# A change to a kernel

A Trainium2 kernel in Tile for eight cores. Each change is traced through the code before it is run; then its result is given, and at the end why.

## The inputs

From the reference program:

~~~python
kernel_name = 'mk_seq_preln_d1_jaxref_r4_0dbe1c'
_drawn_inputs = setup_float32
def setup_float32(seed: int=0):
    np.random.seed(seed)
    _w = jnp.asarray
    def _L0_attn_setup():
        import jax, jax.numpy as jnp
        import numpy as np
        import math
        D_MODEL = 256
        NUM_HEADS = 16
        HEAD = D_MODEL // NUM_HEADS
        EPS = 1e-05
        def _layernorm(x, w, b):
            mean = jnp.mean(x, axis=-1, keepdims=True)
            var = jnp.var(x, axis=-1, keepdims=True)
            return (x - mean) * w / jnp.sqrt(var + EPS) + b
        key = jax.random.key(0)
        ks = jax.random.split(key, 5)
        x = jax.random.normal(ks[0], (2, 512, D_MODEL), dtype=jnp.float32)
        wq = jax.random.uniform(ks[1], (NUM_HEADS, D_MODEL, HEAD), dtype=jnp.float32) * 0.02
        wk = jax.random.uniform(ks[2], (NUM_HEADS, D_MODEL, HEAD), dtype=jnp.float32) * 0.02
        wv = jax.random.uniform(ks[3], (NUM_HEADS, D_MODEL, HEAD), dtype=jnp.float32) * 0.02
        wo = jax.random.uniform(ks[4], (D_MODEL, D_MODEL), dtype=jnp.float32) * 0.02
        ln_w = jnp.ones((D_MODEL,), dtype=jnp.float32)
        ln_b = jnp.zeros((D_MODEL,), dtype=jnp.float32)
        return {'x': x, 'ln_w': ln_w, 'ln_b': ln_b, 'wq': wq, 'wk': wk, 'wv': wv, 'wo': wo}
    _L0_attn_in = _L0_attn_setup()
    def _L0_ffn_setup():
        import jax, jax.numpy as jnp
        import numpy as np
        B, T, E, C, H, G = (2, 512, 8, 256, 512, 16)
        key = jax.random.key(0)
        ks = jax.random.split(key, 7)
        return {'hidden_states': jax.random.normal(ks[0], (B, T, C), jnp.float32), 'w_red': jax.random.normal(ks[1], (C, G), jnp.float32) * 0.02, 'wg': jax.random.normal(ks[2], (E, G), jnp.float32), 'W1': jax.random.normal(ks[3], (E, C, H), jnp.float32) * 0.02, 'b1': jax.random.normal(ks[4], (E, H), jnp.float32) * 0.02, 'W2': jax.random.normal(ks[5], (E, H, C), jnp.float32) * 0.02, 'b2': jax.random.normal(ks[6], (E, C), jnp.float32) * 0.02}
    _L0_ffn_in = _L0_ffn_setup()
    _d = {'L0_attn_x': _L0_attn_in['x'], 'L0_attn_ln_w': _L0_attn_in['ln_w'], 'L0_attn_ln_b': _L0_attn_in['ln_b'], 'L0_attn_wq': _L0_attn_in['wq'], 'L0_attn_wk': _L0_attn_in['wk'], 'L0_attn_wv': _L0_attn_in['wv'], 'L0_attn_wo': _L0_attn_in['wo'], 'L0_ffn_w_red': _L0_ffn_in['w_red'], 'L0_ffn_wg': _L0_ffn_in['wg'], 'L0_ffn_W1': _L0_ffn_in['W1'], 'L0_ffn_b1': _L0_ffn_in['b1'], 'L0_ffn_W2': _L0_ffn_in['W2'], 'L0_ffn_b2': _L0_ffn_in['b2']}
    _x0 = _d['L0_attn_x']
    _d['L0_attn_x'] = jax.random.normal(jax.random.fold_in(jax.random.key(0), 1), (8, 1024, 256), dtype=_x0.dtype)
    del _x0
    return _d
def setup_float32(seed=0):
    import zlib
    import numpy as np
    out = dict(_drawn_inputs(seed))
    spreads = {'L0_attn_ln_w': (1.0, 0.6), 'L0_attn_ln_b': (0.0, 0.404)}
    factors = {'L0_attn_wq': 8.0,
     'L0_attn_wk': 8.0,
     'L0_attn_wv': 8.0,
     'L0_attn_wo': 8.0,
     'L0_ffn_w_red': 7.83,
     'L0_ffn_wg': 7.818,
     'L0_ffn_W1': 7.767,
     'L0_ffn_b1': 64.0,
     'L0_ffn_W2': 7.547,
     'L0_ffn_b2': 200.0}
    for name, (base, spread) in spreads.items():
        noise = np.random.default_rng([zlib.crc32(name.encode()), seed]).standard_normal(out[name].shape)
        drawn = base * np.exp(spread * noise) if base else spread * noise
        out[name] = jnp.asarray(drawn.astype(out[name].dtype))
    for name, factor in factors.items():
        out[name] = (out[name] * factor).astype(out[name].dtype)
    return out
def setup_inputs():
    return {k: jnp.asarray(v).astype(jnp.bfloat16) for k, v in setup_float32(0).items()}
~~~

## The kernel

This version passes the check below. Lines that stand in the diff are not repeated here, as marked.

~~~python
import ml_dtypes
import numpy as np
from concourse import mybir
# ... lines 4 to 26 stand in the diff
    x = ins["L0_attn_x"]
    out = outs[0]
    ctab = nc.inline_tensor(_consts(), name="ctab")
    with (
        tc.sbuf_pool(name="const", bufs=1) as cp,
        tc.sbuf_pool(name="work", bufs=2) as wp,
        tc.sbuf_pool(name="prob", bufs=6) as pp,
# ... lines 34 to 389 stand in the diff
~~~

## The check

Each version is built for the chip and then run in the instruction-level simulator with its race detector on. The run must end, and the outputs must be finite and agree with the reference within bounds. A version can fail by a data race, a semaphore race, a deadlock, NaN or inf, wrong values, a read of memory that it has not written, or a refusal by the build. The simulator fills memory that was never written with NaN and refuses most reads of bytes that still belong to an earlier tile. Tile gives a tile its slot at its first write; tiles of one tag take their slots in the order in which the code first writes them, while other ready work may be reordered; a deadlock over slots is found when the kernel is built. The race detector takes semaphore waits and drains, with what follows from them, as order. Queue order serves between TensorE's matmuls and transposes, except in the row-tile case below; on another engine it does not order a compute instruction's write after an earlier compute instruction's read, whatever the distance. It also counts as data races, when nothing orders them, two engines on one PSUM bank and 32-partition quadrant, reads included; two matmuls from different row tiles of one tiling mode into one bank and quadrant; and two Pool instructions in which different Q7 cores both read or both write the same 16 partitions, the cores being counted from each operand's start partition. A wait on an engine's compute instruction covers its earlier compute instructions. Most reads of SBUF or PSUM bytes last written under another tensor's name are refused, padding included.

## Change 1, to the kernel above

~~~diff
--- before.py
+++ after.py
@@ -4,23 +4,29 @@
 F32 = mybir.dt.float32
 BF = mybir.dt.bfloat16
 U32 = mybir.dt.uint32
+I32 = mybir.dt.int32
 U16 = mybir.dt.uint16
 ACT = mybir.ActivationFunctionType
 ALU = mybir.AluOpType
 AX = mybir.AxisListType
+ENG = mybir.EngineType
 NT = 8
 SHIFT = 55.0
-BATCHES = [[0, 1], [2, 3], [4, 5], [6], [7]]
-GROUPS = [[0, 1, 2, 3], [4, 5, 6], [7]]
+GROUPS = [[0, 1, 2, 3, 4], [5, 6, 7]]
+SENDS = [[0, 1, 2, 3, 4], [5, 6], [7]]
+MAGIC = float(0x5F3759DF)
 def input_shard_spec():
     return {"L0_attn_x": (("core_a", "core_b", "hbm"), None, None)}
 def _consts():
-    c = np.zeros((128, 416), np.float32)
+    c = np.zeros((128, 418), np.float32)
     c[:, 0:128] = np.eye(128)
     c[:, 160:192] = 8.0
+    c[:, 224:256] = 8.0
     for t in range(128):
         c[t, 256 + (127 - t) // 4] = 16.0 ** ((127 - t) % 4)
     c[0, 288:416] = 1.0
+    for p in range(128):
+        c[p, 416 + (p // 16) % 2] = 0.25
     return c.astype(ml_dtypes.bfloat16)
 def kernel(tc, ins, outs):
     nc = tc.nc
@@ -34,356 +40,437 @@
         tc.psum_pool(name="ps_s", bufs=3) as pss,
         tc.psum_pool(name="ps_a", bufs=1) as psa,
         tc.psum_pool(name="ps_m", bufs=1) as psm,
+        tc.manual_schedule(engines={ENG.PE, ENG.Activation, ENG.SP}),
     ):
+        nc.scalar.preload_act_table_set("exp_and_others")
         x_sb = cp.tile([128, NT, 256], BF, name="x_sb")
         xr = x[0].rearrange("(i p) c -> p i c", p=128)
-        nc.sync.dma_start(out=x_sb[:, 0:4, :], in_=xr[:, 0:4, :])
-        ct = cp.tile([128, 416], BF, name="ct")
-        nc.scalar.dma_start(out=ct[:], in_=ctab[:, :])
-        ident, base8, cst, e1 = ct[:, 0:128], ct[:, 128:256], ct[:, 256:288], ct[:, 288:416]
+        ct = cp.tile([128, 418], BF, name="ct")
         lnw = cp.tile([128, 2], BF, name="lnw")
         lnb = cp.tile([128, 2], BF, name="lnb")
-        nc.sync.dma_start(out=lnw[:], in_=ins["L0_attn_ln_w"].rearrange("(k c) -> c k", c=128))
-        nc.scalar.dma_start(out=lnb[:], in_=ins["L0_attn_ln_b"].rearrange("(k c) -> c k", c=128))
-        wqp = cp.tile([128, 2, 16, 32], BF, name="wqp")
-        wkp = cp.tile([128, 2, 16, 32], BF, name="wkp")
+        wq = cp.tile([128, 2, 16, 16], BF, name="wq")
+        wk = cp.tile([128, 2, 16, 16], BF, name="wk")
         wv = cp.tile([128, 2, 16, 16], BF, name="wv")
-        nc.vector.memset(wqp[:], 0.0)
-        nc.vector.memset(wkp[:], 0.0)
-        for kc in range(2):
-            sl = slice(kc * 128, kc * 128 + 128)
-            nc.scalar.dma_start(out=wqp[:, kc, :, 0:16], in_=ins["L0_attn_wq"][:, sl, :].rearrange("h c e -> c h e"))
-            nc.sync.dma_start(out=wkp[:, kc, :, 0:16], in_=ins["L0_attn_wk"][:, sl, :].rearrange("h c e -> c h e"))
-        nc.sync.dma_start(out=x_sb[:, 4:8, :], in_=xr[:, 4:8, :])
-        for kc in range(2):
-            sl = slice(kc * 128, kc * 128 + 128)
-            nc.scalar.dma_start(out=wv[:, kc, :, :], in_=ins["L0_attn_wv"][:, sl, :].rearrange("h c e -> c h e"))
         wo = cp.tile([128, 2, 256], BF, name="wo")
-        nc.sync.dma_start(out=wo[:], in_=ins["L0_attn_wo"].rearrange("(k c) d -> c k d", c=128))
         wred = cp.tile([128, 2, 16], BF, name="wred")
-        nc.sync.dma_start(out=wred[:], in_=ins["L0_ffn_w_red"].rearrange("(k c) g -> c k g", c=128))
         wg = cp.tile([8, 16], BF, name="wg")
-        nc.sync.dma_start(out=wg[:], in_=ins["L0_ffn_wg"][:, :])
         w1s = cp.tile([128, 4, 4, 512], BF, name="w1s")
         w2s = cp.tile([128, 8, 4, 256], BF, name="w2s")
         b1s = cp.tile([128, 4, 512], BF, name="b1s")
         b2s = cp.tile([128, 4, 256], BF, name="b2s")
+        ident, base8, cst, e1 = ct[:, 0:128], ct[:, 128:256], ct[:, 256:288], ct[:, 288:416]
+        def load_heads(dst, src, kc):
+            nc.sync.dma_start(out=dst[:, kc], in_=src[:, kc * 128:kc * 128 + 128, :].rearrange("h c e -> c h e"))
+        nc.sync.dma_start(out=x_sb[:, 0:1, :], in_=xr[:, 0:1, :])
+        nc.sync.dma_start(out=ct[:], in_=ctab[:, :])
+        load_heads(wk, ins["L0_attn_wk"], 0)
+        nc.sync.dma_start(out=lnw[:], in_=ins["L0_attn_ln_w"].rearrange("(k c) -> c k", c=128))
+        nc.sync.dma_start(out=lnb[:], in_=ins["L0_attn_ln_b"].rearrange("(k c) -> c k", c=128))
+        load_heads(wk, ins["L0_attn_wk"], 1)
+        load_heads(wq, ins["L0_attn_wq"], 0)
+        load_heads(wq, ins["L0_attn_wq"], 1)
+        nc.sync.dma_start(out=x_sb[:, 1:4, :], in_=xr[:, 1:4, :])
+        load_heads(wv, ins["L0_attn_wv"], 0)
+        load_heads(wv, ins["L0_attn_wv"], 1)
+        nc.sync.dma_start(out=x_sb[:, 4:8, :], in_=xr[:, 4:8, :])
+        nc.sync.dma_start(out=wo[:], in_=ins["L0_attn_wo"].rearrange("(k c) d -> c k d", c=128))
+        nc.sync.dma_start(out=wred[:], in_=ins["L0_ffn_w_red"].rearrange("(k c) g -> c k g", c=128))
+        nc.sync.dma_start(out=wg[:], in_=ins["L0_ffn_wg"][:, :])
         nc.gpsimd.memset(b1s[:], 0.0)
-        nc.gpsimd.memset(b2s[:], 0.0)
+        for g in range(2):
+            nc.sync.dma_start(out=b1s[32 * g:32 * g + 1], in_=ins["L0_ffn_b1"][4 * g:4 * g + 4, :].unsqueeze(0))
         for g in range(4):
             ps = slice(32 * g, 32 * g + 32)
             e0, kk = 4 * (g % 2), g // 2
             for s in range(4):
                 r0 = 64 * s + 32 * kk
                 nc.sync.dma_start(out=w1s[ps, s], in_=ins["L0_ffn_W1"][e0:e0 + 4, r0:r0 + 32, :].rearrange("e q n -> q e n"))
+        nc.gpsimd.memset(b2s[:], 0.0)
+        for g in range(2):
+            nc.sync.dma_start(out=b2s[32 * g:32 * g + 1], in_=ins["L0_ffn_b2"][4 * g:4 * g + 4, :].unsqueeze(0))
         for g in range(4):
             ps = slice(32 * g, 32 * g + 32)
             e0, kk = 4 * (g % 2), g // 2
             for s in range(8):
                 r0 = 64 * s + 32 * kk
                 nc.sync.dma_start(out=w2s[ps, s], in_=ins["L0_ffn_W2"][e0:e0 + 4, r0:r0 + 32, :].rearrange("e q n -> q e n"))
-        for g in range(2):
-            nc.sync.dma_start(out=b1s[32 * g:32 * g + 1], in_=ins["L0_ffn_b1"][4 * g:4 * g + 4, :].unsqueeze(0))
-            nc.sync.dma_start(out=b2s[32 * g:32 * g + 1], in_=ins["L0_ffn_b2"][4 * g:4 * g + 4, :].unsqueeze(0))
         zeros = cp.tile([128, 272], BF, name="zeros")
         nc.vector.memset(zeros[:], 0.0)
-        eps = cp.tile([128, 1], F32, name="eps")
-        nc.vector.memset(eps[:], 1e-5)
-        nc.scalar.preload_act_table_set("natural_log_exp_and_others")
+        va = cp.tile([128, NT, 16, 17], BF, name="va")
+        nc.gpsimd.memset(va[:, :, :, 16:17], 1.0)
+        zT = [[cp.tile([128, 2, 128], BF, name=f"zT{a}{b}") for b in range(2)] for a in range(2)]
+        gT = [[cp.tile([128, 4, 128], BF, name=f"gT{a}{b}") for b in range(2)] for a in range(2)]
+        for a in range(2):
+            for b in range(2):
+                o = slice(64 - 64 * b, 128 - 64 * b)
+                nc.gpsimd.memset(zT[a][b][o], 0.0)
+                nc.gpsimd.memset(gT[a][b][o], 0.0)
         st = cp.tile([128, NT, 6], F32, name="st")
         mv = cp.tile([128, NT, 2], F32, name="mv")
-        r1 = cp.tile([128, NT], F32, name="r1")
-        r12 = cp.tile([128, NT], F32, name="r12")
-        v2 = cp.tile([128, NT], F32, name="v2")
+        ab = cp.tile([128, 2, NT], F32, name="ab")
+        rr = cp.tile([128, 2, NT], F32, name="rr")
+        r1p = cp.tile([128, NT], F32, name="r1p")
+        m1 = cp.tile([128, NT], F32, name="m1")
         xn = cp.tile([128, NT, 256], BF, name="xn")
         yT = cp.tile([128, 2, NT * 128], BF, name="yT")
         qT = cp.tile([128, 4, NT * 128], BF, name="qT")
-        kT = cp.tile([128, 4, NT * 128], BF, name="kT")
-        va = cp.tile([128, NT, 16, 17], BF, name="va")
-        nc.gpsimd.memset(va[:, :, :, 16:17], 1.0)
+        kT = cp.tile([128, 2, NT * 128], BF, name="kT")
         lnwf = cp.tile([128, 2], F32, name="lnwf")
         lnbf = cp.tile([128, 2], F32, name="lnbf")
-        identf = cp.tile([128, 128], F32, name="identf")
-        def ln_half(hf):
-            ts = slice(4 * hf, 4 * hf + 4)
-            for i in range(4 * hf, 4 * hf + 4):
-                nc.vector.bn_stats(st[:, i, :], x_sb[:, i, :])
-            for i in range(4 * hf, 4 * hf + 4):
-                nc.vector.bn_aggr(mv[:, i, :], st[:, i, :])
-            var = mv[:, ts, 1]
-            nc.scalar.activation(r1[:, ts], var, ACT.Ln, bias=eps[:])
-            nc.scalar.activation(r1[:, ts], r1[:, ts], ACT.Exp, scale=-0.5)
-            nc.vector.tensor_mul(v2[:, ts], var, r1[:, ts])
-            nc.vector.tensor_mul(v2[:, ts], v2[:, ts], r1[:, ts])
-            nc.scalar.activation(r12[:, ts], v2[:, ts], ACT.Ln, bias=eps[:])
-            nc.scalar.activation(r12[:, ts], r12[:, ts], ACT.Exp, scale=-0.5)
-            nc.vector.tensor_mul(r12[:, ts], r12[:, ts], r1[:, ts])
-            for i in range(4 * hf, 4 * hf + 4):
-                nc.vector.tensor_scalar(xn[:, i, :], x_sb[:, i, :], mv[:, i, 0:1], r12[:, i:i + 1], ALU.subtract, ALU.mult)
-        def proj_half(hf, first):
-            for kc in range(2):
-                tp = (pss if first else psm).tile([128, 512], BF, name="tp", tag="s" if first else "misc")
-                for i in range(4):
-                    nc.tensor.transpose(tp[:, i * 128:(i + 1) * 128], xn[:, 4 * hf + i, kc * 128:(kc + 1) * 128], ident)
-                nc.vector.tensor_scalar(yT[:, kc, hf * 512:(hf + 1) * 512], tp[:], lnwf[:, kc:kc + 1], lnbf[:, kc:kc + 1], ALU.mult, ALU.add)
-                yield
-            cs = slice(hf * 512, hf * 512 + 512)
-            for j in range(4):
-                for a, w in ((0, wqp), (1, wkp)):
-                    if first:
-                        p = pss.tile([128, 512], F32, name="pj", tag="s")
-                    else:
-                        p = psm.tile([128, 512], F32, name="pj", tag="misc")
-                    for kc in range(2):
-                        nc.tensor.matmul(p[:], w[:, kc, 4 * j:4 * j + 4, :].rearrange("p a b -> p (a b)"), yT[:, kc, cs], start=kc == 0, stop=kc == 1)
-                    if a == 1:
-                        nc.vector.tensor_copy(kT[:, j, cs], p[:])
-                    elif first:
-                        nc.scalar.activation(qT[:, j, cs], p[:], ACT.Copy, scale=0.25)
-                    else:
-                        nc.vector.tensor_scalar_mul(qT[:, j, cs], p[:], 0.25)
-                    yield
-            for i2 in range(2):
-                if first:
-                    p = pss.tile([128, 2, 256], F32, name="pv", tag="s")
-                else:
-                    p = psm.tile([128, 2, 256], F32, name="pv", tag="misc")
-                for ii in range(2):
-                    i = 4 * hf + 2 * i2 + ii
-                    for kc in range(2):
-                        nc.tensor.matmul(p[:, ii, :], yT[:, kc, i * 128:(i + 1) * 128], wv[:, kc].rearrange("p a b -> p (a b)"), start=kc == 0, stop=kc == 1)
-                i = 4 * hf + 2 * i2
-                nc.vector.tensor_copy(va[:, i:i + 2, :, 0:16], p[:].rearrange("p a (h e) -> p a h e", h=16))
-                yield
+        msk = cp.tile([128, 2], F32, name="msk")
         ghl = cp.tile([128, 2, 16], BF, name="ghl")
-        def gate_weights():
-            nc.gpsimd.tensor_copy(identf[:], ident)
-            wgf = cp.tile([8, 16], F32, name="wgf")
-            wgsq = cp.tile([8, 16], F32, name="wgsq")
-            nc.vector.tensor_copy(wgf[:], wg[:])
-            nc.vector.tensor_mul(wgsq[:], wgf[:], wgf[:])
-            ss = cp.tile([8, 1], F32, name="ss")
-            nc.vector.reduce_sum(ss[:], wgsq[:], axis=AX.X)
-            nc.vector.tensor_scalar_max(ss[:], ss[:], 1e-8)
-            rn = cp.tile([8, 1], F32, name="rn")
-            nc.scalar.activation(rn[:], ss[:], ACT.Ln)
-            nc.scalar.activation(rn[:], rn[:], ACT.Exp, scale=-0.5)
-            wgn = cp.tile([8, 16], F32, name="wgn")
-            nc.vector.tensor_scalar_mul(wgn[:], wgf[:], rn[:])
-            wredf = cp.tile([128, 2, 16], F32, name="wredf")
-            nc.vector.tensor_copy(wredf[:], wred[:])
-            yield
-            gps = psm.tile([128, 512], F32, name="gps", tag="misc")
-            nc.tensor.transpose(gps[0:16, 0:8], wgn[:], identf[0:8, 0:8])
-            for kc in range(2):
-                nc.tensor.transpose(gps[0:16, 128 + kc * 128:256 + kc * 128], wredf[:, kc, :], identf[:])
-            gT = cp.tile([16, 384], F32, name="gT")
-            nc.vector.tensor_copy(gT[:, 0:8], gps[0:16, 0:8])
-            nc.vector.tensor_copy(gT[:, 128:384], gps[0:16, 128:384])
-            yield
-            gp2 = psm.tile([128, 512], F32, name="gp2", tag="misc")
-            for kc in range(2):
-                nc.tensor.matmul(gp2[:, kc * 8:kc * 8 + 8], gT[:, 128 + kc * 128:256 + kc * 128], gT[:, 0:8], start=True, stop=True)
-            gp2v = gp2[:, 0:16].rearrange("p (k e) -> p k e", k=2)
-            nc.vector.tensor_copy(ghl[:, :, 0:8], gp2v)
-            nc.vector.tensor_sub(ghl[:, :, 8:16], gp2v, ghl[:, :, 0:8])
-            yield
-        zT = [cp.tile([128, 2, 4, 128], BF, name=f"zT{a}") for a in range(2)]
-        gTt = [cp.tile([128, 8, 128], BF, name=f"gTt{a}") for a in range(2)]
-        for a in range(2):
-            nc.gpsimd.memset(zT[a][64:128], 0.0)
-            nc.gpsimd.memset(gTt[a][64:128], 0.0)
         tags = cp.tile([128, NT, 32], U16, name="tags")
+        l8 = cp.tile([128, NT, 8], F32, name="l8")
         score = cp.tile([128, NT], F32, name="score")
         x1 = cp.tile([128, NT, 256], F32, name="x1")
         at = cp.tile([128, NT, 256], BF, name="at")
         hs = cp.tile([128, NT, 512], F32, name="hs")
         gs = cp.tile([128, NT, 512], BF, name="gs")
         res = cp.tile([128, NT, 256], BF, name="res")
-        every = [cp.tile([128, 8, len(g), 256], BF, name=f"every{a}") for a, g in enumerate(GROUPS)]
+        every = [cp.tile([128, 8, len(g), 256], BF, name=f"every{a}") for a, g in enumerate(SENDS)]
+        def rsqrt(eng, y, a, t, u):
+            eng.tensor_scalar(y.bitcast(I32), a.bitcast(I32), -0.5, MAGIC, ALU.mult, ALU.add)
+            for _ in range(3):
+                eng.tensor_mul(t, y, y)
+                if eng is nc.vector:
+                    eng.scalar_tensor_tensor(u, a, -0.5, t, ALU.mult, ALU.mult)
+                    eng.scalar_tensor_tensor(y, u, 1.5, y, ALU.add, ALU.mult)
+                else:
+                    eng.tensor_mul(u, a, t)
+                    eng.tensor_scalar(u, u, -0.5, 1.5, ALU.mult, ALU.add)
+                    eng.tensor_mul(y, u, y)
+        def ln(t0, n):
+            ts = slice(t0, t0 + n)
+            for i in range(t0, t0 + n):
+                nc.vector.bn_stats(st[:, i, :], x_sb[:, i, :])
+            for i in range(t0, t0 + n):
+                nc.vector.bn_aggr(mv[:, i, :], st[:, i, :])
+            nc.vector.tensor_scalar_add(ab[:, 0, ts], mv[:, ts, 1], 1e-5)
+            nc.vector.tensor_scalar(ab[:, 1, ts], mv[:, ts, 1], 1.0 + 1e-5, 1e-10, ALU.mult, ALU.add)
+            t = wp.tile([128, 2, n], F32, name=f"lt{n}")
+            u = wp.tile([128, 2, n], F32, name=f"lu{n}")
+            rsqrt(nc.vector, rr[:, :, ts], ab[:, :, ts], t[:], u[:])
+            for i in range(t0, t0 + n):
+                nc.vector.tensor_scalar(xn[:, i, :], x_sb[:, i, :], mv[:, i, 0:1], rr[:, 1, i:i + 1], ALU.subtract, ALU.mult)
+        def base(t0, n):
+            ts = slice(t0, t0 + n)
+            nc.gpsimd.tensor_scalar_add(r1p[:, ts], rr[:, 0, ts], 1.0)
+            nc.gpsimd.tensor_mul(m1[:, ts], mv[:, ts, 0], rr[:, 0, ts])
+            for i in range(t0, t0 + n):
+                nc.gpsimd.tensor_scalar(x1[:, i, :], x_sb[:, i, :], r1p[:, i:i + 1], m1[:, i:i + 1], ALU.mult, ALU.subtract)
+        misc = psm.tile([128, 2, 256], F32, name="misc")
+        turn = [0]
+        def ptile(shape, dt, name, first=False):
+            if first:
+                return pss.tile(shape, dt, name=name, tag="s")
+            v = misc[0:shape[0], turn[0], :]
+            turn[0] ^= 1
+            n = shape[1] * (shape[2] if len(shape) == 3 else 1)
+            if dt == BF:
+                v = v.bitcast(BF)
+            v = v[:, 0:n]
+            if len(shape) == 3:
+                v = v.rearrange("p (a b) -> p a b", a=shape[1])
+            return v
+        def proj(i, first=False):
+            cs = slice(i * 128, i * 128 + 128)
+            tp = ptile([128, 2, 128], BF, "tp", first)
+            for kc in range(2):
+                nc.tensor.transpose(tp[:, kc, :], xn[:, i, kc * 128:(kc + 1) * 128], ident)
+            for kc in range(2):
+                nc.vector.tensor_scalar(yT[:, kc, cs], tp[:, kc, :], lnwf[:, kc:kc + 1], lnbf[:, kc:kc + 1], ALU.mult, ALU.add)
+            yield 2
+            for w, kind in ((wk, 0), (wq, 1)):
+                p = ptile([128, 2, 128], F32, "pj", first)
+                for c in range(2):
+                    for kc in range(2):
+                        nc.tensor.matmul(p[:, c, :], w[:, kc, 8 * c:8 * c + 8, :].rearrange("p a b -> p (a b)"), yT[:, kc, cs], start=kc == 0, stop=kc == 1)
+                if kind == 0:
+                    nc.vector.tensor_copy(kT[:, :, cs], p[:])
+                else:
+                    nc.vector.tensor_mul(
+                        qT[:, :, cs].rearrange("p (c a) t -> p c a t", a=2),
+                        p[:].unsqueeze(2).to_broadcast([128, 2, 2, 128]),
+                        msk[:].unsqueeze(1).unsqueeze(3).to_broadcast([128, 2, 2, 128]))
+                yield 1
+            p = ptile([128, 256], F32, "pv")
+            for kc in range(2):
+                nc.tensor.matmul(p[:], yT[:, kc, cs], wv[:, kc].rearrange("p a b -> p (a b)"), start=kc == 0, stop=kc == 1)
+            nc.vector.tensor_copy(va[:, i, :, 0:16], p[:].rearrange("p (h e) -> p h e", h=16))
+            yield 1
+        def gate_weights():
+            identf = cp.tile([128, 128], F32, name="identf")
+            nc.gpsimd.tensor_copy(identf[:], ident)
+            wgf = cp.tile([8, 16], F32, name="wgf")
+            wgsq = cp.tile([8, 16], F32, name="wgsq")
+            ss = cp.tile([8, 1], F32, name="ss")
+            rn = cp.tile([8, 1], F32, name="rn")
+            t = cp.tile([8, 1], F32, name="gwt")
+            u = cp.tile([8, 1], F32, name="gwu")
+            wgn = cp.tile([8, 16], F32, name="wgn")
+            wredf = cp.tile([128, 2, 16], F32, name="wredf")
+            nc.gpsimd.tensor_copy(wgf[:], wg[:])
+            nc.gpsimd.tensor_mul(wgsq[:], wgf[:], wgf[:])
+            nc.vector.reduce_sum(ss[:], wgsq[:], axis=AX.X)
+            nc.gpsimd.tensor_scalar_max(ss[:], ss[:], 1e-8)
+            rsqrt(nc.gpsimd, rn[:], ss[:], t[:], u[:])
+            nc.gpsimd.tensor_scalar_mul(wgn[:], wgf[:], rn[:])
+            nc.gpsimd.tensor_copy(wredf[:], wred[:])
+            yield 4
+            gps = ptile([16, 256], F32, "gps")
+            for kc in range(2):
+                nc.tensor.transpose(gps[:, kc * 128:128 + kc * 128], wredf[:, kc, :], identf[:])
+            wT = cp.tile([16, 256], F32, name="wT")
+            nc.vector.tensor_copy(wT[:], gps[:])
+            gp1 = ptile([16, 8], F32, "gp1")
+            nc.tensor.transpose(gp1[:], wgn[:], identf[0:8, 0:8])
+            gn = cp.tile([16, 8], F32, name="gn")
+            nc.vector.tensor_copy(gn[:], gp1[:])
+            yield 2
+            gp2 = ptile([128, 2, 8], F32, "gp2")
+            for kc in range(2):
+                nc.tensor.matmul(gp2[:, kc, :], wT[:, kc * 128:128 + kc * 128], gn[:], start=True, stop=True)
+            nc.vector.tensor_copy(ghl[:, :, 0:8], gp2[:])
+            nc.vector.tensor_sub(ghl[:, :, 8:16], gp2[:], ghl[:, :, 0:8])
+            yield 1
         def divide(i, acc):
-            m1 = wp.tile([128, 1], F32, name="m1")
-            r1p = wp.tile([128, 1], F32, name="r1p")
-            av = acc[:, 0:272].rearrange("p (h e) -> p h e", e=17)
+            av = acc[:].rearrange("p (h e) -> p h e", e=17)
             rl = wp.tile([128, 16], F32, name="rl")
             nc.vector.reciprocal(rl[:], av[:, :, 16])
             nc.vector.tensor_mul(at[:, i, :].rearrange("p (h e) -> p h e", h=16), av[:, :, 0:16], rl[:].unsqueeze(2).to_broadcast([128, 16, 16]))
-            nc.vector.tensor_mul(m1[:], mv[:, i, 0:1], r1[:, i:i + 1])
-            nc.vector.tensor_scalar_add(r1p[:], r1[:, i:i + 1], 1.0)
-            nc.vector.tensor_scalar(x1[:, i, :], x_sb[:, i, :], r1p[:], m1[:], ALU.mult, ALU.subtract)
-        def post(bi):
-            tiles = BATCHES[bi]
-            n = len(tiles)
-            t0 = tiles[0]
-            tp = psm.tile([128, 2, 2, 128], BF, name="tpa", tag="misc")
-            for a, i in enumerate(tiles):
-                for kc in range(2):
-                    nc.tensor.transpose(tp[:, a, kc, :], at[:, i, kc * 128:(kc + 1) * 128], ident)
-            aT = wp.tile([128, 2, 2, 128], BF, name="aT")
-            nc.vector.tensor_copy(aT[:, 0:n], tp[:, 0:n])
-            yield
-            ow = psm.tile([128, 2, 256], F32, name="ow", tag="misc")
-            for a in range(n):
-                for kc in range(2):
-                    nc.tensor.matmul(ow[:, a], aT[:, a, kc, :], wo[:, kc, :], start=kc == 0, stop=kc == 1)
-            nc.vector.tensor_add(x1[:, t0:t0 + n, :], ow[:, 0:n], x1[:, t0:t0 + n, :])
-            st2 = wp.tile([128, 2, 6], F32, name="st2")
-            mv2 = wp.tile([128, 2, 2], F32, name="mv2")
-            for a in range(n):
-                nc.vector.bn_stats(st2[:, a], x1[:, t0 + a])
-            for a in range(n):
-                nc.vector.bn_aggr(mv2[:, a], st2[:, a])
-            rs = wp.tile([128, 2], F32, name="rs")
-            nc.scalar.activation(rs[:, 0:n], mv2[:, 0:n, 1], ACT.Ln, bias=eps[:])
-            nc.scalar.activation(rs[:, 0:n], rs[:, 0:n], ACT.Exp, scale=-0.5)
-            z = wp.tile([128, 2, 256], BF, name="z")
-            for a in range(n):
-                nc.vector.tensor_scalar(z[:, a], x1[:, t0 + a], mv2[:, a, 0:1], rs[:, a:a + 1], ALU.subtract, ALU.mult)
-            yield
-            zTb = zT[bi % 2]
-            tp2 = psm.tile([64, 2, 4, 128], BF, name="tpz", tag="misc")
-            for a in range(n):
+        hdone = set()
+        odone = set()
+        def post(i):
+            last = i == NT - 1
+            tp = ptile([128, 2, 128], BF, "tpa")
+            for kc in range(2):
+                nc.tensor.transpose(tp[:, kc, :], at[:, i, kc * 128:(kc + 1) * 128], ident)
+            aT = wp.tile([128, 2, 128], BF, name="aT")
+            nc.vector.tensor_copy(aT[:], tp[:])
+            yield 1
+            ow = ptile([128, 256], F32, "ow")
+            for kc in range(2):
+                nc.tensor.matmul(ow[:], aT[:, kc, :], wo[:, kc, :], start=kc == 0, stop=kc == 1)
+            nc.vector.tensor_add(x1[:, i, :], ow[:], x1[:, i, :])
+            st2 = wp.tile([128, 6], F32, name="st2")
+            mv2 = wp.tile([128, 2], F32, name="mv2")
+            nc.vector.bn_stats(st2[:], x1[:, i, :])
+            nc.vector.bn_aggr(mv2[:], st2[:])
+            rs = wp.tile([128, 4], F32, name="rs")
+            eng = nc.vector if last else nc.gpsimd
+            eng.tensor_scalar_add(rs[:, 0:1], mv2[:, 1:2], 1e-5)
+            rsqrt(eng, rs[:, 1:2], rs[:, 0:1], rs[:, 2:3], rs[:, 3:4])
+            z = wp.tile([128, 256], BF, name="z")
+            nc.vector.tensor_scalar(z[:], x1[:, i, :], mv2[:, 0:1], rs[:, 1:2], ALU.subtract, ALU.mult)
+            yield 4
+            while i >= 2 and i - 2 not in hdone:
+                yield 0
+            ze, zo = zT[i % 2]
+            tp2 = ptile([128, 2, 128], BF, "tpz")
+            for kc in range(2):
+                nc.tensor.transpose(tp2[:, kc, :], z[:, kc * 128:(kc + 1) * 128], ident)
+            nc.vector.tensor_copy(ze[0:64], tp2[0:64])
+            nc.vector.tensor_copy(zo[64:128], tp2[64:128])
+            yield 2
+            lg = ptile([128, 16], F32, "lg")
+            for kc in range(2):
+                for b, zz in enumerate((ze, zo)):
+                    nc.tensor.matmul(lg[:], zz[:, kc, :], ghl[:, kc, :], start=kc + b == 0, stop=kc + b == 2)
+            lo = wp.tile([128, 8], F32, name="lo")
+            nc.vector.tensor_copy(lo[:], lg[:, 8:16])
+            nc.vector.tensor_add(l8[:, i], lg[:, 0:8], lo[:])
+            mx = wp.tile([128, 8], F32, name="mx")
+            ix = wp.tile([128, 8], U32, name="ix")
+            nc.vector.max_with_indices(mx[:], ix[:], l8[:, i])
+            ixf = wp.tile([128, 1], F32, name="ixf")
+            nc.vector.tensor_copy(ixf[:], ix[:, 0:1])
+            tb = wp.tile([128, 128], BF, name="tb")
+            nc.vector.tensor_scalar(tb[:], base8, ixf[:], None, ALU.add)
+            nc.vector.tensor_scalar(l8[:, i], l8[:, i], mx[:, 0:1], None, ALU.subtract)
+            yield 2
+            tg = ptile([128, 32], F32, "tg")
+            nc.tensor.matmul(tg[:], tb[:], cst, start=True, stop=True)
+            nc.vector.tensor_copy(tags[:, i, :], tg[:])
+            yield 1
+            for hf in range(2):
+                hsl = slice(256 * hf, 256 * hf + 256)
+                h = ptile([128, 256], F32, "h")
+                nc.tensor.matmul_sparse(h[:], e1, tags[:, i, :], b1s[:, :, hsl], start=True, stop=False)
                 for s in range(4):
-                    nc.tensor.transpose(tp2[:, a, s, :], z[:, a, s * 64:(s + 1) * 64], ident)
-            nc.vector.tensor_copy(zTb[0:64, 0:n], tp2[:, 0:n])
-            yield
-            lg = psm.tile([128, 2, 16], F32, name="lg", tag="misc")
-            for a in range(n):
-                for s in range(4):
-                    nc.tensor.matmul(lg[:, a], zTb[:, a, s, :], gz[:, s, :], start=s == 0, stop=s == 3)
-            lo = wp.tile([128, 2, 8], F32, name="lo")
-            nc.vector.tensor_copy(lo[:, 0:n], lg[:, 0:n, 8:16])
-            l8 = wp.tile([128, 2, 8], F32, name="l8")
-            nc.vector.tensor_add(l8[:, 0:n], lg[:, 0:n, 0:8], lo[:, 0:n])
-            tb = wp.tile([128, 2, 128], BF, name="tb")
-            for a in range(n):
-                mx = wp.tile([128, 8], F32, name="mx")
-                ix = wp.tile([128, 8], U32, name="ix")
-                nc.vector.max_with_indices(mx[:], ix[:], l8[:, a])
-                ixf = wp.tile([128, 1], F32, name="ixf")
-                nc.vector.tensor_copy(ixf[:], ix[:, 0:1])
-                nc.vector.tensor_scalar(tb[:, a], base8, ixf[:], None, ALU.add)
-                nm = wp.tile([128, 1], F32, name="nm")
-                nc.vector.tensor_scalar_mul(nm[:], mx[:, 0:1], -1.0)
-                e8 = wp.tile([128, 8], F32, name="e8")
-                se = wp.tile([128, 1], F32, name="se")
-                nc.scalar.activation(e8[:], l8[:, a], ACT.Exp, bias=nm[:], accum_out=se[:])
-                nc.vector.reciprocal(score[:, t0 + a:t0 + a + 1], se[:])
-            yield
-            tg = psm.tile([128, 2, 32], F32, name="tg", tag="misc")
-            for a in range(n):
-                nc.tensor.matmul(tg[:, a], tb[:, a], cst, start=True, stop=True)
-            nc.vector.tensor_copy(tags[:, t0:t0 + n, :], tg[:, 0:n])
-            yield
-            for a, i in enumerate(tiles):
-                h = psm.tile([128, 512], F32, name="h", tag="misc")
-                nc.tensor.matmul_sparse(h[:], e1, tags[:, i, :], b1s[:], start=True, stop=False)
-                for s in range(4):
-                    nc.tensor.matmul_sparse(h[:], zTb[:, a, s, :], tags[:, i, :], w1s[:, s], start=False, stop=s == 3)
-                if i == NT - 1:
-                    nc.scalar.activation(gs[:, i, :], h[:], ACT.Gelu)
+                    nc.tensor.matmul_sparse(h[:], zT[i % 2][s % 2][:, s // 2, :], tags[:, i, :], w1s[:, s, :, hsl], start=False, stop=s == 3)
+                if last:
+                    nc.scalar.activation(gs[:, i, hsl], h[:], ACT.Gelu)
                 else:
-                    nc.vector.tensor_copy(hs[:, i, :], h[:])
-                yield
-            for gi, grp in enumerate(GROUPS):
-                if grp[-1] == tiles[-1]:
-                    yield from second(gi)
-        def second(gi):
-            grp = GROUPS[gi]
+                    nc.vector.tensor_copy(hs[:, i, hsl], h[:])
+                yield 1
+            hdone.add(i)
+            if i == GROUPS[0][-1]:
+                gelu_group(0)
+            elif i == NT - 1:
+                scores([i], True)
+                push(second(i))
+        def scores(grp, use_tanh):
             t0, n = grp[0], len(grp)
-            if grp[-1] != NT - 1:
-                nc.scalar.activation(gs[:, t0:t0 + n, :], hs[:, t0:t0 + n, :], ACT.Gelu)
-                yield
-            for i in grp:
-                gt = gTt[i % 2]
-                tp = psm.tile([64, 8, 128], BF, name="tpg", tag="misc")
-                for s in range(8):
-                    nc.tensor.transpose(tp[:, s, :], gs[:, i, s * 64:(s + 1) * 64], ident)
-                nc.vector.tensor_copy(gt[0:64], tp[:])
-                yield
-                o = psm.tile([128, 256], F32, name="o", tag="misc")
-                nc.tensor.matmul_sparse(o[:], e1, tags[:, i, :], b2s[:], start=True, stop=False)
-                for s in range(8):
-                    nc.tensor.matmul_sparse(o[:], gt[:, s, :], tags[:, i, :], w2s[:, s], start=False, stop=s == 7)
-                nc.vector.scalar_tensor_tensor(res[:, i, :], o[:], score[:, i:i + 1], x1[:, i, :], ALU.mult, ALU.add)
-                yield
-            sl = slice(t0, t0 + n)
+            ts = slice(t0, t0 + n)
+            e = wp.tile([128, n, 8], F32, name=f"e{n}")
+            if not use_tanh:
+                nc.scalar.activation(e[:], l8[:, ts], ACT.Exp)
+                se = wp.tile([128, n], F32, name=f"se{n}")
+                nc.vector.reduce_sum(se[:], e[:], axis=AX.X)
+            else:
+                nc.scalar.activation(e[:], l8[:, ts], ACT.Tanh, scale=0.5)
+                nc.vector.tensor_scalar(e[:], e[:], -1.0, 1.0, ALU.mult, ALU.add)
+                nc.vector.reciprocal(e[:], e[:])
+                se = wp.tile([128, n], F32, name=f"se{n}")
+                nc.vector.reduce_sum(se[:], e[:], axis=AX.X)
+                nc.vector.tensor_scalar(se[:], se[:], 2.0, -8.0, ALU.mult, ALU.add)
+            nc.vector.reciprocal(score[:, ts], se[:])
+        def gelu_group(gi):
+            if gi == 0:
+                todo = GROUPS[0]
+                scores(todo, False)
+            else:
+                todo = GROUPS[1][:-1]
+            nc.scalar.preload_act_table_set("gelu_and_others")
+            for i in todo:
+                nc.scalar.activation(gs[:, i, :], hs[:, i, :], ACT.Gelu)
+            if gi == 1:
+                scores(todo, True)
+            if gi == 0:
+                nc.scalar.preload_act_table_set("exp_and_others")
+            for i in todo:
+                push(second(i), 3)
+        def second(i):
+            while i >= 2 and i - 2 not in odone:
+                yield 0
+            ge, go = gT[i % 2]
+            tp = ptile([128, 4, 128], BF, "tpg")
+            for s in range(4):
+                nc.tensor.transpose(tp[:, s, :], gs[:, i, s * 128:(s + 1) * 128], ident)
+            nc.vector.tensor_copy(ge[0:64], tp[0:64])
+            nc.vector.tensor_copy(go[64:128], tp[64:128])
+            yield 2
+            o = ptile([128, 256], F32, "o")
+            nc.tensor.matmul_sparse(o[:], e1, tags[:, i, :], b2s[:], start=True, stop=False)
+            for s in range(8):
+                nc.tensor.matmul_sparse(o[:], gT[i % 2][s % 2][:, s // 2, :], tags[:, i, :], w2s[:, s], start=False, stop=s == 7)
+            nc.vector.scalar_tensor_tensor(res[:, i, :], o[:], score[:, i:i + 1], x1[:, i, :], ALU.mult, ALU.add)
+            odone.add(i)
+            yield 1
+            for gi, grp in enumerate(SENDS):
+                if grp[-1] == i:
+                    send(gi)
+        def send(gi):
+            grp = SENDS[gi]
+            t0, n = grp[0], len(grp)
             ev = every[gi]
             with tc.collective(replica_groups=[list(range(8))], shared_outs=[ev[:]], sems=1) as cc:
                 (recv,) = cc.sems
                 cc.remote_dma_broadcast_einops(
-                    ev[:].rearrange("p r a c -> p r (a c)"), res[:, sl].rearrange("p a c -> p (a c)"), remote_sem=recv, repeat="R p f -> S p R f")
+                    ev[:].rearrange("p r a c -> p r (a c)"), res[:, t0:t0 + n].rearrange("p a c -> p (a c)"), remote_sem=recv, repeat="R p f -> S p R f")
                 cc.wait_inc(recv, 16, acquire=[ev[:]])
             for r in range(8):
-                eng = nc.sync if r % 2 == 0 else nc.scalar
-                eng.dma_start(out=out[r, t0 * 128:(t0 + n) * 128, :].rearrange("(a p) c -> p a c", p=128), in_=ev[:, r])
-            yield
-        gz = cp.tile([128, 4, 16], BF, name="gz")
-        def gate_spread():
-            nc.gpsimd.memset(gz[:], 0.0)
-            for s in range(4):
-                kc, hf = divmod(s, 2)
-                nc.vector.tensor_copy(gz[0:64, s, :], ghl[64 * hf:64 * hf + 64, kc, :])
-            yield
-        fillers = []
+                nc.sync.dma_start(out=out[r, t0 * 128:(t0 + n) * 128, :].rearrange("(a p) c -> p a c", p=128), in_=ev[:, r])
+        slot = [0]
+        queue = []
+        def push(gen, lag=0, front=False):
+            e = [gen, slot[0] + lag]
+            if front:
+                queue.insert(0, e)
+            else:
+                queue.append(e)
+            return e
+        def step(e):
+            try:
+                lag = next(e[0])
+                e[1] = slot[0] + lag
+                return lag > 0
+            except StopIteration:
+                queue.remove(e)
+                return False
         def fill(n):
-            while n > 0 and fillers:
-                try:
-                    next(fillers[0])
-                    n -= 1
-                except StopIteration:
-                    fillers.pop(0)
-        def drain_all():
-            while fillers:
-                fill(100)
-        ln_half(0)
+            for e in list(queue):
+                if n <= 0:
+                    break
+                if e in queue and e[1] <= slot[0]:
+                    if step(e):
+                        n -= 1
+            slot[0] += 1
+        def finish(e):
+            while e in queue:
+                step(e)
+        ln(0, 1)
         nc.vector.tensor_copy(lnwf[:], lnw[:])
         nc.vector.tensor_copy(lnbf[:], lnb[:])
-        for _ in proj_half(0, True):
+        nc.vector.tensor_copy(msk[:], ct[:, 416:418])
+        for _ in proj(0, True):
             pass
-        ln_half(1)
-        fillers.append(proj_half(1, False))
-        fillers.append(gate_weights())
-        fillers.append(gate_spread())
-        pend = []
+        ln(1, 3)
+        base(0, 4)
+        projs = {1: push(proj(1))}
         def pv(item):
             i, tb, Ps, acc, last = item
             for pr in range(2):
                 for gi in range(2):
                     for j in range(4):
-                        hh = 4 * j + 2 * pr + gi
+                        hh = 8 * (j // 2) + 2 * (2 * pr + gi) + j % 2
                         nc.tensor.matmul(acc[:, hh * 17:hh * 17 + 17], Ps[pr][:, gi, j, :], va[:, tb, hh, :], start=False, stop=last, skip_group_check=True)
             if last:
                 divide(i, acc)
-                for bi, tl in enumerate(BATCHES):
-                    if tl[-1] == i:
-                        fillers.append(post(bi))
+                push(post(i), 2)
+        units = []
         for i in range(NT):
-            if i == 4:
-                drain_all() if False else None
             order = [i] + list(range(i))
-            acc = None
             for n, tb in enumerate(order):
-                sps = [pss.tile([128, 2, 4, 128], F32, name=f"sp{pr}", tag="s") for pr in range(2)]
-                for j in range(4):
-                    for g in range(4):
-                        gr = slice(32 * g, 32 * g + 32)
-                        nc.tensor.matmul(sps[g // 2][:, g % 2, j, :], kT[gr, j, tb * 128:(tb + 1) * 128], qT[gr, j, i * 128:(i + 1) * 128], start=True, stop=True)
-                Ps = []
-                for pr in range(2):
-                    P = pp.tile([128, 2, 4, 128], BF, name="P")
-                    nc.scalar.activation(P[:], sps[pr][:], ACT.Exp, bias=-SHIFT)
-                    if tb == i:
-                        Pf = P[:].rearrange("p a b c -> p (a b c)")
-                        nc.gpsimd.affine_select(Pf, Pf, pattern=[[0, 8], [1, 128]], compare_op=ALU.is_ge, fill=0.0, base=0, channel_multiplier=-1)
-                    Ps.append(P)
-                if pend:
-                    pv(pend.pop(0))
-                if acc is None:
-                    acc = psa.tile([128, 512], F32, name="acc")
-                    nc.tensor.matmul(acc[:, 0:272], zeros[:, 0:128], zeros[:, 0:272], start=True, stop=False, skip_group_check=True)
-                pend.append((i, tb, Ps, acc, n == len(order) - 1))
-                fill(4 if i < 4 else 2)
+                units.append((i, tb, n == 0, n == len(order) - 1))
+        accs = {}
+        def qk(u):
+            i, tb, first, last = units[u]
+            sps = [pss.tile([128, 2, 4, 128], F32, name=f"sp{pr}", tag="s") for pr in range(2)]
+            for j in range(4):
+                for g in range(4):
+                    gr = slice(32 * g, 32 * g + 32)
+                    nc.tensor.matmul(sps[g // 2][:, g % 2, j, :], kT[gr, j // 2, tb * 128:(tb + 1) * 128], qT[gr, j, i * 128:(i + 1) * 128], start=True, stop=True)
+            return sps
+        pend = []
+        nxt = qk(0)
+        for u, (i, tb, first, last) in enumerate(units):
+            sps = nxt
+            Ps = []
+            for pr in range(2):
+                P = pp.tile([128, 2, 4, 128], BF, name="P")
+                nc.scalar.activation(P[:], sps[pr][:], ACT.Exp, bias=-SHIFT)
+                if tb == i:
+                    Pf = P[:].rearrange("p a b c -> p (a b c)")
+                    nc.gpsimd.affine_select(Pf, Pf, pattern=[[0, 8], [1, 128]], compare_op=ALU.is_ge, fill=0.0, base=0, channel_multiplier=-1)
+                Ps.append(P)
+            if first:
+                if i == 0:
+                    projs[2] = push(proj(2))
+                    push(gate_weights())
+                elif i == 1:
+                    ln(4, 4)
+                    base(4, 4)
+                    projs[3] = push(proj(3), front=True)
+                elif i + 2 < NT:
+                    projs[i + 2] = push(proj(i + 2), front=True)
+            fill(2)
+            if last and i + 1 < NT:
+                finish(projs[i + 1])
+            if u + 1 < len(units):
+                nxt = qk(u + 1)
+            if pend and not pend[0][4] or len(pend) > 0:
+                pv(pend.pop(0))
+            if i not in accs:
+                acc = psa.tile([128, 272], F32, name="acc")
+                nc.tensor.matmul(acc[:], zeros[:, 0:128], zeros[:], start=True, stop=False, skip_group_check=True)
+                accs[i] = acc
+            pend.append((i, tb, Ps, accs[i], last))
+            fill(1)
         while pend:
             pv(pend.pop(0))
-        drain_all()
+        while not {5, 6} <= hdone:
+            fill(2)
+        gelu_group(1)
+        while queue:
+            fill(4)
~~~

### Trace

1. Hunks in order.
 - Constants: `I32`, `ENG`, new `GROUPS`, `SENDS`, `MAGIC`. `ct` grows to 418 columns, with base 8 also at 224:256 and a 0.25 head mask at 416:418.
 - Pools: `tc.manual_schedule` on PE, Activation and SP.
 - Loads: reordered, all on `nc.sync`; `wq`/`wk` unpadded.
 - `zT`/`gT` become even/odd pairs, with the opposite half zeroed on Pool.
 - `kT` has 2 chunks; `qT` has 4 masked ones.
 - `rsqrt` replaces Ln/Exp; `base` builds `x1` on Pool.
 - `misc` is one PSUM bank, handed out in halves by `ptile`.
 - `post`/`second` work per tile; `scores`, `gelu_group` and `send` are split out.
 - The queue gains lags, and QK runs one unit ahead.

2. PSUM space. `sp` is [128,2,4,128] F32, 4 KiB, so 2 banks by 3 buffers makes 6. `acc` takes 1 bank (272 x 4 = 1088 B) and `misc` takes 1 (2 x 256 x 4 = 2048 B). The total is 8 of 8 banks. The largest `ptile` is `tpg`, 4 x 128 BF = 1024 B, exactly a half after `bitcast(BF)`.

3. Do two halves of one bank spoil each other's sums? The Trainium skill's PSUM page says a first matmul clears written-bits for the whole bank but leaves data. Each accumulation (`pj`, `pv`, `ow`, `lg`, `h`, `o`) runs from start to stop inside one generator step, with no yield between, and PE keeps code order. In `pj`, c=0 finishes before c=1 starts. `lg` starts at `kc + b == 0` and stops at 2, so it has one start and one stop. No open sum is cut.

4. A bank collision: DVE reading half 0 while PE writes half 1? Both halves are one tensor, `misc`, and Tile serialises two engines on one bank within a tensor. Reuse of a half after `turn[0] ^= 1` twice is likewise an ordinary write-after-read on that tensor.

5. Row tiles in `qk`. `sps[g // 2][:, g % 2, j, :]` puts g=0..3 in four separate banks. A slot moving from pr0 to pr1 changes row tile, but the Exp read lies between. `gp1` (K=8) and `gp2` (K=16) start at partition 0, so they bring no second row tile into `misc`.

6. Head arithmetic. `kT` chunk c, partition p holds head 8c + p//16. Group g therefore holds heads 8c+2g and 8c+2g+1. `qT` column j=2c+a is multiplied by `msk[:, a]`, which is 0.25 only where (p//16)%2 = a, leaving head 8c+2g+a. `pv` uses `8 * (j // 2) + 2 * (2 * pr + gi) + j % 2`, the same number; for j=3, pr=1, gi=0 both give 13. The `tensor_mul` has three free dimensions and one PSUM input; `msk` is written from `ct` before `proj(0, True)`.

7. Sparse operand. The old layout uses nibble e for rows 0..31 and 8+e for rows 32..63. This agrees with weights at partition 32*(nibble//4), element nibble%4. New rows 64..95 get e and 96..127 get 8+e, so upper rows select the same 64 weight rows. For s=3, `zT[i % 2][1][:, 1, :]` is nonzero on partitions 64..127, holding z rows 192..255 = 64*3 onward. For `w2s`, s=7 gives `gT[..][1][:, 3]`, columns 448..511. The largest tag is 15*4369 = 65535, which fits U16. The e1 row is still only partition 0.

8. Are the zero halves complete? b=0 gives `o` = 64:128 and b=1 gives 0:64. `ze[0:64]` and `zo[64:128]`, and for `gT` `ge[0:64]` and `go[64:128]`, are the only later writes, so no NaN remains. Pool writes each such byte once.

9. `rsqrt`. `-0.5*int + MAGIC` is done in fp32, as the skill's Vector page says of integers. For a = 1 it is 1.597e9 - 0.533e9, inside int32, and lost low bits only disturb the seed. Three Newton steps follow. `ab[:, 1]` = var(1+1e-5)+1e-10 equals (var+eps)(var/(var+eps)+eps), the old product. Pool takes the branch without `scalar_tensor_tensor`; its operands are SBUF only (`mv2`, `rs`, `ss`). `base` also reads only `x_sb`, `rr` and `mv`, giving x(1+r1) - mean*r1 as before.

10. Is `ghl` written before the first `lg`? Slots run by hand:
 - u0 `fill(2)` steps proj1 and proj2; proj1 is finished; `fill(1)` starts the gate, due at 5.
 - u1 pushes post(0), due at 5. proj3, proj2 and then proj4 take the next budgets.
 - At slot 7 the gate takes its second step, due at 9. At slot 8 post(0) takes its first.
 - At slot 10 (u5) the gate writes `ghl`, while post(0) is still before `z`.
 So the write comes first.

11. Can `scores([0..4])`, Gelu or `send(0)` run before a member is done? post(4) reaches `gelu_group(0)` after its own h steps. post(3) stands earlier in the queue, waits on hdone 1 rather than 2, and has identical lags, so it stays ahead. The same induction holds for `second`: 0 and 1 go first, then 2 and 3, and 4 waits for odone 2. `res[:, 0:5]` is complete at `send(0)`. For 5 and 6, the loop `while not {5, 6} <= hdone` precedes `gelu_group(1)`. second(7) waits for odone 5, and its send covers only tile 7.

12. Slots and engine order. `acc` for i+1 is first written after the `pv` that pops unit (i, last) and emits `divide`. `qk(u+1)` needs a slot freed by Exp(u), coded before it. P has 6 buffers; at most two units are live. `z` for post(i+2) may wait on post(i)'s transposes, but post(i+2)'s own PE use sits behind hdone(i), so PE never waits on it early. Gelu on ACT follows h matmuls already emitted. `finish(projs[i + 1])` ends, since `proj` never yields 0. No cycle appears.

13. Softmax score. With x = l8 - max, 1 - tanh(x/2) = 2/(e^x+1). Its reciprocal, summed over 8, doubled, less 8, gives the sum of e^x. `mx` is subtracted from `l8` after the index search and after `lo` is added. `Tanh` beside Gelu may cost a table load; the skill says the back end puts loads where needed.

14. Loads. `x_sb` arrives as 0:1, 1:4, 4:8, covering 8 tiles; `ln(0,1)`, `ln(1,3)`, `ln(4,4)` match. The b1s/b2s row loads follow the Pool memsets of the same tile, which depend on nothing, so SP is not stuck. `every` sums to 8*(5+2+1)*256*2 B = 32 KiB, unchanged. SBUF is around 153 KiB of constants, 12 KiB of P and small work tiles, well under 208.

15. Weighing. Nothing traced reads unwritten bytes, leaves an access unordered or changes the mathematics. The riskiest new access is the halved bank `misc`, closed by whole groups per generator step on an in-order PE and by same-tensor bank tracking. Remaining doubt lies in `manual_schedule` and int32 immediates on Pool, whose builder rules are not printed. The forecast is a pass.

Verdict before the run: it passes the check (chance of passing: 77 in 100).

### Result

The version passed the check.

## Why change 1 passed

A near version read memory that it had not written, or went out of bounds:

~~~text
concourse.bass_interp.WorkerFailure: Worker process crashed during simulation: 1 (exit code 1), 2 (exit code 1), 4 (exit code 1)
Worker 1 raised RuntimeError: Attempt to read data for sbuf tensor hs_237 (id: 49) accessed memory that's partially uninitialized
(The other workers' errors are in this exception's `raised`, and on stderr.)
~~~

From that version to this one (the hunks that bear on the fault; 8 others are left out):

~~~diff
--- before.py
+++ after.py
@@ -461,4 +470,6 @@
         while pend:
             pv(pend.pop(0))
+        while not {5, 6} <= hdone:
+            fill(2)
         gelu_group(1)
         while queue:
~~~

The place most likely to break is the tail. `gelu_group(1)` takes `todo = GROUPS[1][:-1]`, tiles 5 and 6, and emits `nc.scalar.activation(gs[:, i, :], hs[:, i, :], ACT.Gelu)`. The only writer of those rows is `nc.vector.tensor_copy(hs[:, i, hsl], h[:])`, in the two h steps of a `post` generator that `fill` advances under a budget and lags. Emptying `pend` does not finish those generators.

This version has `while not {5, 6} <= hdone:` with `fill(2)` before `gelu_group(1)`. `hdone.add(i)` stands after both halves, so each Gelu is traced after its writes and depends on them. The loop ends because each `fill` raises `slot[0]`, letting lags expire.

The near version went straight from the `pend` loop to `gelu_group(1)`, and the simulator refused a read of `hs_237`, "partially uninitialized". The message names the tensor, not the tile; likely it is tile 5 or 6 with an h half not yet traced. The rule comes from code and message: a read traced before its write has no dependence on it, so Tile adds no wait.

For tiles 0 to 4, `gelu_group(0)` follows post(4)'s own h steps, and the earlier posts stay ahead in the queue with equal lags. The pass settles nothing about the chip.

The trace in hindsight. The forecast was right. Step 11 decided it: it asked whether Gelu can run before a member is done and closed tiles 5 and 6 with `while not {5, 6} <= hdone`, the very line the near version lacks. Recounted: the slots of step 10 (gate at 7, post(0) at 8, `ghl` at 10), the eight banks, head 13, tag 65535 and about 153 KiB all hold. Step 15 ranks the halved `misc` bank as riskiest, while the near run failed at the generator order of step 11. The result settles the open doubt of step 15: the build accepted `manual_schedule` and the int32 `rsqrt` on Pool, and the values agreed in the simulator.

To carry over. When a change spreads work over generators advanced by budgets and lags, check for each consumer traced outside a generator that some line forces the producing steps to be traced first; an emptied list of other work does not.
